# A change to a kernel

A Trainium2 kernel in raw Bass. Each change is traced through the code before it is run; then its result is given, and at the end why.

## The inputs

From the reference program:

~~~python
kernel_name = 'mk_vit_tower_cls_d1_tok_img256_3e24b0'
~~~

The reference program's inputs, by name, type and shape:

~~~text
x: float32 [32, 256, 64, 64]
cls_tok: float32 [1, 1, 256]
L0_tok_ln_q_w: float32 [256]
L0_tok_ln_q_b: float32 [256]
L0_tok_Wq: float32 [256, 256]
L0_tok_ln_kv_w: float32 [256]
L0_tok_ln_kv_b: float32 [256]
L0_tok_Wkv: float32 [512, 256]
L0_tok_proj_w: float32 [256, 256]
L0_tok_proj_b: float32 [256]
L0_attn_W_ih: float32 [256, 256]
L0_attn_W_hh: float32 [256, 256]
L0_attn_b_ih: float32 [256]
L0_attn_b_hh: float32 [256]
L0_ffn_router_w: float32 [8, 256]
L0_ffn_w1: float32 [8, 256, 256]
L0_ffn_b1: float32 [8, 256]
L0_ffn_w2: float32 [8, 256, 256]
L0_ffn_b2: float32 [8, 256]
~~~

## The kernel

This version passes the check below. Parts that the changes do not touch are left out, as marked.

~~~python
from contextlib import ExitStack
import concourse.bass as bass
from concourse import mybir
P = 128
F32 = mybir.dt.float32
F16 = mybir.dt.float16
ALU = mybir.AluOpType
ACT = mybir.ActivationFunctionType
X = mybir.AxisListType.X
B, C, IMG, STRIDE = 32, 256, 64, 4
HEADS, E = 8, 8
NPIX = STRIDE * STRIDE
D = C // HEADS
CC = C // P
TOKS = (IMG // STRIDE) ** 2
UNITS = B * TOKS // P
HALVES = TOKS // P
GP = P // NPIX
G = P // GP
PIX = P * NPIX
XBUF = 4
PT = 64
WSC = 64.0
# ... lines 24 to 30 left out
        self.two = k % 2
    def count(self, per, plus):
        return self.j * (self.width * per) + (self.k * per + plus)
class Unit(Turn):
    width = XBUF
    def __init__(self, j, k):
        super().__init__(j, k)
        self.x = k % XBUF
    def before(self, n=1):
        return Unit(self.j, self.k - n)
class Chunk(Turn):
    width = 2
    def __init__(self, j, k, last=False):
        super().__init__(j, k)
        self.last = last
# ... lines 46 to 51 left out
def wait(eng, sem, unit, per, plus):
    v = unit.count(per, plus)
    if isinstance(v, int) and v <= 0:
        return
    eng.wait_ge(sem, v)
def wait_all(eng, waits):
    values = [(sem, unit.count(per, plus)) for sem, unit, per, plus in waits]
    for _, v in values:
        eng.compute_val(v)
    for sem, v in values:
        if not isinstance(v, int) or v > 0:
# ... lines 63 to 79 stand in the diff
    ctx = ExitStack()
    with ctx:
        def sb(name, shape, dt=F32):
# ... lines 83 to 85 left out
        ident = sb("ident", [P, P])
# ... lines 87 to 101 left out
        pj_s = sb("pj_s", [P, CC, C])
        ih_s = sb("ih_s", [P, CC, C])
        hh_s = sb("hh_s", [P, CC, C])
        qb_row = sb("qb_row", [P, C])
        cvec = sb("cvec", [P, C])
        wk_st = sb("wk_st", [P, HEADS, C], F16)
        eps_c = sb("eps_c", [P, 1])
        held = sb("held", [P, 1])
        half_neg = sb("half_neg", [P, G])
# ... lines 111 to 113 left out
        def sa(name, shape, dt=F32):
            return stage_a.enter_context(nc.sbuf_tensor(name, shape, dt))
# ... lines 116 to 120 left out
        rc = [sa(f"rc{i}", [P, C]) for i in range(XBUF)]
# ... lines 122 to 126 left out
        qsT = sa("qsT", [P, HEADS, P], F16)
        u_s = [sa(f"u{i}", [P, CC, HEADS, P]) for i in range(2)]
# ... lines 129 to 132 left out
        sc2 = sa("sc2", [P, G, HEADS])
# ... lines 134 to 138 left out
        pr = sa("pr", [P, GP, NPIX])
        pc = sa("pc", [P, G, HEADS])
# ... lines 141 to 143 left out
        pdl = sa("pdl", [P, G, HEADS, GP], F16)
# ... lines 145 to 149 left out
        v_e = sa("v_e", [P, G])
        rs_px = [sa(f"rs_px{i}", [P, G]) for i in range(2)]
        qst = sa("qst", [P, 6])
        qmv = sa("qmv", [P, 2])
        qve = sa("qve", [P, 1])
# ... lines 155 to 161 stand in the diff
        h_rs = sa("h_rs", [P, 1])
        xn = sa("xn", [P, C])
        xnT = sa("xnT", [P, CC, P + 1])
        hT = [sa(f"hT{i}", [P, CC, P + 1]) for i in range(2)]
# ... lines 166 to 172 stand in the diff
            z_low pc_split tx_free
            rT_ps q_ps qs_ps u_ps xT_ps s_ps c_ps pt_ps z_ps a_ps at_ps pj_ps nt_ps h_ps ht_ps
            rT_done xT_done u_done z_done ag_done agT_done ex_done xnT_done hT_done
            q_stat q_var q_done q_split qsT_done st_done px_var s_masked s_summed sc_done c_max c_sub
            p_sum p_rec p_done pc_done h_done h_stat h_var xn_done h2_done h2_out""".split()
        s = {n: sem(n) for n in names}
        x_in = [s["x0_in"], s["x1_in"], s["x2_in"], s["x3_in"]]
        stage_wk = x_s[1][:, :, :].rearrange("p c (h n) -> p (c h) n", n=C)[:, 0:HEADS, :]
        stage_wk32 = x_s[1][:, :, :].rearrange("p c (h n) -> p (c h) n", n=C)[:, HEADS:2 * HEADS, :]
# ... lines 182 to 213 left out
        def load_x(sp, u, ahead):
# ... lines 215 to 217 left out
            if not (isinstance(t.j, int) and t.j * XBUF + t.k < 0):
                wait_all(sp, [(s["xT_ps"], t, 8, 8), (s["s_ps"], t, 2, 2), (s["r_done"], t, 1, 1)])
            k = (u.k + ahead) % XBUF
            sp.dma_start(x_s[k][:, :, :], xg[n]).then_inc(x_in[k], 16)
        def wait_x(eng, u):
            eng.wait_ge(x_in[u.x], u.j * 16 + (u.k // XBUF + 1) * 16)
        @block.sync
        def _(sp):
            sp.dma_start(x_s[0][:, :, :], xg[0]).then_inc(x_in[0], 16)
            sync_prep(sp)
            sp.dma_start(x_s[3][:, :, :], xg[3]).then_inc(x_in[3], 16)
            sp.wait_ge(s["w_ready_dve"], 1)
# ... lines 230 to 245 stand in the diff
        @block.gpsimd
        def _(pool):
            pool.memset(avg[:, :], 1.0 / C).then_inc(s["avg_set"], 1)
            pool.memset(half_neg[:, :], -0.5).then_inc(s["avg_set"], 1)
            pool.memset(eps_c[:, :], EPS).then_inc(s["avg_set"], 1)
            for i in range(2):
                pool.memset(hT[i][:, :, :], 0.0).then_inc(s["avg_set"], 1)
            pool.memset(xnT[:, :, :], 0.0).then_inc(s["avg_set"], 1)
            pool.wait_ge(s["avg_set"], 6)
            pool.wait_ge(s["cls_dve"], 3)
            pool.tensor_tensor(crs, cve, half_neg[0:B, 0:1], ALU.pow).then_inc(s["cls_pool"], 1)
            STEPS = CC * P // PT
            def pooling(pool, u, c, q, q0):
                xv = x_s[u.x][:, c, :].rearrange("p (t n) -> p t n", n=NPIX)[:, q * PT:(q + 1) * PT, :]
                base = 3 * q0
                pool.tensor_tensor(add8[:, :, :], xv[:, :, 0:8], xv[:, :, 8:16], ALU.add).then_inc(s["pool_adds"], 1)
                wait(pool, s["pool_adds"], u, 3 * STEPS, base + 1)
                pool.tensor_tensor(add4[:, :, :], add8[:, :, 0:4], add8[:, :, 4:8], ALU.add).then_inc(s["pool_adds"], 1)
                wait(pool, s["pool_adds"], u, 3 * STEPS, base + 2)
                pool.tensor_tensor(add2[:, :, :], add4[:, :, 0:2], add4[:, :, 2:4], ALU.add).then_inc(s["pool_adds"], 1)
                wait(pool, s["pool_adds"], u, 3 * STEPS, base + 3)
                i = pool.tensor_tensor(r_s[u.two][:, c, q * PT:(q + 1) * PT], add2[:, :, 0], add2[:, :, 1], ALU.add)
                if q0 == STEPS - 1:
                    i.then_inc(s["r_done"], 1)
            def pool_part(pool, u, parts):
                for n in parts:
                    if n == 0:
                        wait_x(pool, u)
# ... lines 274 to 283 stand in the diff
                    wait(pool, s["qve_done"], u, 1, 1)
                    pool.tensor_tensor(q_rs[:, :], qve[:, :], half_neg[:, 0:1], ALU.pow).then_inc(s["q_rs_done"], 1)
                if back:
                    wait(pool, s["pc_split"], w, 2, 2)
                    for part, dst in ((pch, pdh), (pcl, pdl)):
                        pool.tensor_tensor(dst[:, :, :, :].rearrange("p g h t -> p (g h) t"),
# ... lines 290 to 316 stand in the diff
        def _(act):
            act.wait_ge(s["consts_in"], 16 * NCONST)
            act.wait_ge(s["avg_set"], 6)
            act.activation(rnn_b[:, 0:1], bih_c[:, 0:1], ACT.Identity, bias=bhh_c[:, 0:1]).then_inc(s["prep_act"], 1)
            act.activation(rnn_b[:, 1:2], bih_c[:, 1:2], ACT.Identity, bias=bhh_c[:, 1:2]).then_inc(s["prep_act"], 1)
            act.wait_ge(s["prep_pe"], 3)
            act.activation(vb_col, MI[0][:, 0:CC], ACT.Copy).then_inc(s["prep_act"], 1)
            act.wait_ge(s["cls_pe"], 1)
            act.activation(xnT[:, :, P:P + 1], MI[1][:, 0:CC * B].rearrange("p (c b) -> p c b", b=B)[:, :, 0:1],
                           ACT.Copy).then_inc(s["w_ready_act"], 1)
            def x_out(act, u, fills):
                for f in fills:
                    wait(act, s["xT_ps"], u, 8, f + 1)
                    act.activation(xTh[u.x][:, 2 * f:2 * f + 2, :],
                                   TX[f % 2][:, :].rearrange("p (g c) -> p g c", c=C), ACT.Copy).then_inc(s["xT_done"], 1)
            def z_out(act, w, fills):
                for f in fills:
                    wait(act, s["z_ps"], w, 4, f + 1)
# ... lines 335 to 385 stand in the diff
            over_slots(act, slot)
        @block.tensor
        def _(pe):
            mm = pe.matmul
# ... lines 390 to 392 left out
            for i, w in ((0, sq), (1, sv)):
                for c in range(CC):
                    last = mm(US[i][:, 0:C], avg[:, :], w[:, c, :], start=(c == 0), stop=(c == CC - 1))
# ... lines 396 to 415 left out
            def x_turn(pe, u, fills):
                for f in fills:
                    wait(pe, s["tx_free"], u, 8, f - 1)
                    for i in range(2):
                        g = 2 * f + i
                        for c in range(CC):
                            last = pe.transpose(TX[f % 2][:, i * C + c * P:i * C + (c + 1) * P],
                                                x_s[u.x][:, c, g * P:(g + 1) * P], ident[:, :])
                    last.then_inc(s["xT_ps"], 1)
            def weigh(pe, w, fills):
                for f in fills:
                    c, half = f // 2, f % 2
# ... lines 428 to 436 stand in the diff
                        g = half * 8 + i
                        o = bank[:, :, i * GP:(i + 1) * GP]
                        hi, lo = xTh[w.x][:, g, c * P:(c + 1) * P], xTl[w.x][:, g, c * P:(c + 1) * P]
                        mm(o, hi, pdh[:, g, :, :], start=True, stop=False)
                        mm(o, hi, pdl[:, g, :, :], start=False, stop=False)
                        last = mm(o, lo, pdh[:, g, :, :], start=False, stop=True)
                    last.then_inc(s["z_ps"], 1)
            def score(pe, v, quarter):
                f = quarter // 2
                if quarter == 0:
                    wait(pe, s["u_done"], v, 4, 4)
                if quarter % 2 == 0:
                    wait(pe, s["s_masked"], v, 2, f)
                for i in range(4 * (quarter % 2), 4 * (quarter % 2) + 4):
                    g = f * 8 + i
                    for c in range(CC):
                        last = mm(US[0][:, i * 64:(i + 1) * 64], x_s[v.x][:, c, g * P:(g + 1) * P],
# ... lines 454 to 500 stand in the diff
                    q16 = MI[1][:, :].bitcast(F16)
                    for h in range(HEADS):
# ... lines 503 to 516 stand in the diff
                        for c in range(CC):
                            wh, wl = wvh[:, c, h * D:(h + 1) * D], wvl[:, c, h * D:(h + 1) * D]
                            mm(o, zh[:, c, h, :], wh, start=(c == 0), stop=False)
# ... lines 520 to 578 stand in the diff
            n = [0]
            def chain(ins):
# ... lines 581 to 584 left out
            for c in range(CC):
                chain(dve.tensor_scalar(sq[:, c, :], raw_q[:, c, :], lq_w[:, c:c + 1], 1.0 / NPIX, ALU.mult, ALU.mult))
                chain(dve.tensor_scalar(sv[:, c, :], raw_v[:, c, :], lkv_w[:, c:c + 1], None, ALU.mult))
            for c in range(CC):
                chain(dve.tensor_scalar(bq_rep[:, c, :], ident[:, :], 0.0, lq_b[:, c:c + 1], ALU.mult, ALU.add))
            chain(dve.tensor_copy(ident16[:, :], ident[:, :]))
            dve.bn_stats(cst, cls_row[:, :]).then_inc(s["cls_dve"], 1)
# ... lines 592 to 594 left out
            dve.tensor_scalar(cve, cmv[:, 1:2], EPS, None, ALU.add).then_inc(s["cls_dve"], 1)
            dve.wait_ge(s["cls_pool"], 1)
            dve.tensor_scalar(cxn, cls_row[:, :], cmv[:, 0:1], crs, ALU.subtract, ALU.mult).then_inc(s["cls_dve"], 1)
# ... lines 598 to 616 left out
            dve.tensor_tensor(cvec[:, :], ZB[1][:, 0:C], projb_row[:, :], ALU.add).then_inc(s["w_ready_dve"], 1)
            def x_low(dve, u, fills):
                for f in fills:
                    wait(dve, s["xT_done"], u, 8, f + 1)
                    dve.tensor_tensor(xTl[u.x][:, 2 * f:2 * f + 2, :].rearrange("p g c -> p (g c)"), TX[f % 2][:, :],
                                      xTh[u.x][:, 2 * f:2 * f + 2, :].rearrange("p g c -> p (g c)"), ALU.subtract)
                    for i in range(2):
                        ins = dve.bn_stats(st[:, 2 * f + i, :], TX[f % 2][:, i * C:(i + 1) * C])
                    ins.then_inc(s["tx_free"], 1)
            def z_out_low(dve, w, fills):
                for f in fills:
                    wait(dve, s["z_done"], w, 4, f + 1)
                    c, half = f // 2, f % 2
                    dve.scalar_tensor_tensor(zl[:, c, :, half * 64:half * 64 + 64], ZB[f % 2][:, :].rearrange("p (h n) -> p h n", n=64),
                                             1.0 / WSC, zh[:, c, :, half * 64:half * 64 + 64], ALU.mult,
                                             ALU.subtract).then_inc(s["z_low"], 1)
            def unmask(dve, v, f):
                wait(dve, s["s_ps"], v, 2, f + 1)
                dve.tensor_tensor(sm[:, :, :], US[0][:, :].rearrange("p (a t) -> p a t", t=GP),
                                  mask[:, :].unsqueeze(1).to_broadcast([P, G // 2 * HEADS, GP]), ALU.mult).then_inc(s["s_masked"], 1)
# ... lines 637 to 644 stand in the diff
                    wait(dve, s["p_sum"], w, 1, 1)
                    dve.reciprocal(rden[:, :], den[:, :]).then_inc(s["p_rec"], 1)
                    wait(dve, s["p_rec"], w, 1, 1)
# ... lines 648 to 662 stand in the diff
                    wait(dve, s["pd_done"], w, 2, 0)
# ... lines 664 to 671 stand in the diff
                                             ALU.add).then_inc(s["q_done"], 1)
                    wait(dve, s["q_done"], u, 1, 1)
                    qv = q_s[:, :].rearrange("p (h d) -> p h d", d=D)
                    dve.tensor_copy(qs[:, :, 0, :], qv).then_inc(s["q_split"], 1)
                    wait(dve, s["q_split"], u, 3, 1)
# ... lines 677 to 717 stand in the diff
                    dve.tensor_reduce(mx[:, :], cv, X, ALU.max).then_inc(s["c_max"], 1)
# ... lines 719 to 731 stand in the diff
                    wait(dve, s["px_ve_done"], u, 2, 2)
                    dve.scalar_tensor_tensor(v_d[:, :], v_b[:, :], C / 4.0, v_b[:, :], ALU.mult, ALU.mult).then_inc(s["px_var"], 1)
                    wait(dve, s["px_var"], u, 3, 1)
                    dve.tensor_tensor(v_a[:, :], v_d[:, :], v_c[:, :], ALU.add).then_inc(s["px_var"], 1)
                    wait(dve, s["px_var"], u, 3, 2)
                    wait(dve, s["rs_px_done"], u, 1, 0)
                    dve.tensor_scalar(v_e[:, :], v_a[:, :], 1.0 / C, EPS, ALU.mult, ALU.add).then_inc(s["px_var"], 1)
            over_slots(dve, slot)
# ... lines 740 to 788 left out
        def _(sp):
# ... lines 790 to 802 left out
            def chunk(sp, ch):
                if ch.last:
                    wait(sp, s["y_done"], ch, YF, E + 1)
                    sp.dma_start(out[:, 0, :], acc[ch.two][0:B, 0, :]).then_inc(out_done[0], 16)
# ... lines 807 to 816 left out
                for i, img in enumerate(imgs):
                    sp.dma_start(out[img, 1:TOKS + 1, :].rearrange("(t p) c -> p t c", p=P),
                                 acc[ch.two][:, i * HALVES:(i + 1) * HALVES, :]).then_inc(out_done[ch.two], 16)
# ... lines 820 to 830 left out
        def wait_h(eng, ch):
            if ch.last:
                eng.wait_ge(s["cls_h"], 1)
            else:
                eng.wait_ge(hc_in[ch.two], ch.j * 16 + (ch.k // 2 + 1) * 16)
        @block2.gpsimd
        def _(pool):
            def prep(pool, ch):
                n, t = ch.rows, ch.tiles
                wait(pool, s["e_ve"], ch, 1, 1)
                pool.tensor_tensor(ers[0:n, 0:t], eve[0:n, 0:t], half_neg[0:n, 0:t], ALU.pow).then_inc(s["e_rs"], 1)
                wait(pool, s["tok_done"], ch, TPC, t)
                stored = (ch.j + ch.k // 2) * (16 * TPC // HALVES)
                if not isinstance(stored, int) or stored > 0:
                    pool.wait_ge(out_done[ch.two], stored)
                pool.tensor_tensor(acc[ch.two][0:n, 0:t, :], hc[ch.two][0:n, 0:t, :], tok[ch.two][0:n, 0:t, :],
                                   ALU.add).then_inc(s["base_done"], 1)
            prep(pool, Chunk(0, 0))
            def chunk(pool, ch):
                if not ch.last:
                    nxt = ch.next()
# ... lines 852 to 854 left out
        def _(act):
            def turned(act, ch):
                for c in range(CC):
                    wait(act, s["tt_ps"], ch, CC, c + 1)
                    act.activation(th[ch.two][:, c, 0:ch.cols], TT[c][:, 0:ch.cols], ACT.Copy).then_inc(s["th_done"], 1)
            def route_exp(act, ch):
                n, t = ch.rows, ch.tiles
                wait(act, s["route"], ch, ROUTE, 2)
                act.activation(small["le"][0:n, 0:t, :], small["ls"][0:n, 0:t, :], ACT.Exp,
                               scale=1.0 / WSC).then_inc(s["le_done"], 1)
            def gates_turned(act, ch):
                wait(act, s["ct_ps"], ch, 1, 1)
                act.activation(cT[:, 0:ch.cols], TT[0][0:E, 0:ch.cols], ACT.Copy).then_inc(s["cT_done"], 1)
            def gelus(act, ch, e):
                for m in range(CC):
                    wait(act, s["l1_ps"], ch, 2 * E, 2 * e + m + 1)
                    for dst, done in ((g32, "g32_done"), (gh, "gh_done")):
                        act.activation(dst[e % 2][:, m, 0:ch.cols], L1[m][:, 0:ch.cols], ACT.Gelu,
                                       bias=b1_s[:, e, m:m + 1], scale=1.0 / WSC).then_inc(s[done], 1)
# ... lines 874 to 889 left out
        def _(pe):
            mm = pe.matmul
# ... lines 892 to 983 left out
        def _(dve):
            def stats(dve, ch):
                n = ch.rows
                wait_h(dve, ch)
                for i in range(ch.tiles):
                    dve.bn_stats(est[0:n, i, :], hc[ch.two][0:n, i, :]).then_inc(s["e_stat"], 1)
# ... lines 990 to 994 left out
                dve.tensor_scalar(eve[0:n, 0:ch.tiles], emv[0:n, 0:ch.tiles, 1], EPS, None, ALU.add).then_inc(s["e_ve"], 1)
            def normal(dve, ch):
                n = ch.rows
                wait(dve, s["e_rs"], ch, 1, 1)
                for i in range(ch.tiles):
                    dve.tensor_scalar(tok[ch.two][0:n, i, :], hc[ch.two][0:n, i, :], emv[0:n, i, 0:1], ers[0:n, i:i + 1],
                                      ALU.subtract, ALU.mult).then_inc(s["tok_done"], 1)
            def low(dve, ch):
                for c in range(CC):
                    wait(dve, s["th_done"], ch, CC, c + 1)
                    dve.tensor_tensor(tl[ch.two][:, c, 0:ch.cols], TT[c][:, 0:ch.cols], th[ch.two][:, c, 0:ch.cols],
                                      ALU.subtract).then_inc(s["tl_done"], 1)
# ... lines 1007 to 1047 left out
            def gelu_low(dve, ch, e):
                for m in range(CC):
                    wait(dve, s["g32_done"], ch, 2 * E, 2 * e + m + 1)
                    wait(dve, s["gh_done"], ch, 2 * E, 2 * e + m + 1)
                    dve.tensor_tensor(gl[e % 2][:, m, 0:ch.cols], g32[e % 2][:, m, 0:ch.cols], gh[e % 2][:, m, 0:ch.cols],
                                      ALU.subtract).then_inc(s["gl_done"], 1)
# ... lines 1054 to 1077 left out
            dve.tensor_scalar(rt32[:, :, :], rt32[:, :, :], WSC, None, ALU.mult).then_inc(s["rt_scaled"], 1)
# ... lines 1079 to 1081 left out
            dve.tensor_tensor(rtl[:, :, :], rt32[:, :, :], rth[:, :, :], ALU.subtract).then_inc(s["rt_lo"], 1)
# ... lines 1083 to 1153 left out
~~~

## The check

Each version is built for the chip and then run in the instruction-level simulator with its race detector on. The run must end, and the outputs must be finite and agree with the reference within bounds. A version can fail by a data race, a semaphore race, a deadlock, NaN or inf, wrong values, a read of memory that it has not written, or a refusal by the build. The simulator fills memory that was never written with NaN and refuses most reads of bytes that still belong to an earlier tile. The race detector takes semaphore waits and drains, with what follows from them, as order. Queue order serves between TensorE's matmuls and transposes, except in the row-tile case below; on another engine it does not order a compute instruction's write after an earlier compute instruction's read, whatever the distance. It also counts as data races, when nothing orders them, two engines on one PSUM bank and 32-partition quadrant, reads included; two matmuls from different row tiles of one tiling mode into one bank and quadrant; and two Pool instructions in which different Q7 cores both read or both write the same 16 partitions, the cores being counted from each operand's start partition. A wait on an engine's compute instruction covers its earlier compute instructions. Most reads of SBUF or PSUM bytes last written under another tensor's name are refused, padding included.

## Change 1, to the kernel above

~~~diff
--- before.py
+++ after.py
@@ -63,17 +63,16 @@
             eng.wait_ge(sem, v)
 def over_slots(eng, slot, spare=0):
     last = UNITS // XBUF - 1
+    for k in range(XBUF):
+        slot(eng, Unit(0, k), True, k >= 1, k >= 2, k >= 3)
+    with eng.Fori(0, last - spare) as j:
+        for k in range(XBUF, 2 * XBUF):
+            slot(eng, Unit(j, k), True, True, True, True)
+    for n in range(spare):
+        for k in range(XBUF, 2 * XBUF):
+            slot(eng, Unit(last - spare + n, k), True, True, True, True)
     for k in range(3):
-        slot(eng, Unit(0, k), True, k >= 1, k >= 2)
-    with eng.Fori(0, last - spare) as j:
-        for k in range(3, XBUF + 3):
-            slot(eng, Unit(j, k), True, True, True)
-    for n in range(spare):
-        for k in range(3, XBUF + 3):
-            slot(eng, Unit(last - spare + n, k), True, True, True)
-    slot(eng, Unit(last, 3), True, True, True)
-    slot(eng, Unit(last, 4), False, True, True)
-    slot(eng, Unit(last, 5), False, False, True)
+        slot(eng, Unit(last, XBUF + k), False, k < 1, k < 2, True)
 def vit_tower(nc, xg, cls_tok, ln_q_w, ln_q_b, wqT, ln_kv_w, ln_kv_w_col, ln_kv_b, wk, wvT, projT, proj_b,
               wihT, whhT, b_ih, b_hh, routerT, w1, b1, w2, b2, ident_in, mask_in, iota_in, out):
     h2_dram = nc.dram_tensor("h2_dram", [UNITS, P, C], F32, kind="Internal").ap()
@@ -155,7 +154,7 @@
         q_rs = sa("q_rs", [P, 1])
         ag = sa("ag", [P, C])
         agT = sa("agT", [P, CC, P])
-        h_s = [sa(f"h{i}", [P, C]) for i in range(2)]
+        h_s = sa("h_s", [P, C])
         hst = sa("hst", [P, 6])
         hmv = sa("hmv", [P, 2])
         hve = sa("hve", [P, 1])
@@ -166,7 +165,6 @@
         h2 = sa("h2", [P, C])
         pbank = [ctx.enter_context(nc.psum_tensor(f"bank{i}", [P, 512], F32)) for i in range(8)]
         TX, US, ZB, MI = pbank[0:2], pbank[2:4], pbank[4:6], pbank[6:8]
-        UB = [US[1], ZB[0], ZB[1], US[1]]
         names = """consts_in wk_in cls_in prep_in x0_in x1_in x2_in x3_in
             avg_set prep_pe prep_act prep_dve prep_pool cls_pe cls_dve cls_act cls_pool w_ready_dve w_ready_act
             pool_adds r_done qve_done q_rs_done rc_done px_ve_done rs_px_done h_rs_done pd_done clsH_done hve_done
@@ -230,16 +228,16 @@
             sp.wait_ge(s["w_ready_act"], 1)
             for n in (1, 2):
                 sp.dma_start(x_s[n][:, :, :], xg[n]).then_inc(x_in[n], 16)
-            def slot(sp, u, front, mid, back):
-                v, w = u.before(), u.before(2)
+            def slot(sp, u, front, mid, back, end):
+                v, z = u.before(), u.before(3)
                 if mid:
                     t = v.j * XBUF + v.k
                     if not isinstance(t, int) or t + XBUF < UNITS:
                         load_x(sp, v, XBUF)
-                if back:
-                    n = w.j * XBUF + w.k
+                if end:
+                    n = z.j * XBUF + z.k
                     n = n if isinstance(n, int) else sp.snap(n, min_val=0, max_val=UNITS - 1)
-                    wait_all(sp, [(s["h2_done"], w, 1, 1)])
+                    wait_all(sp, [(s["h2_done"], z, 1, 1)])
                     sp.dma_start(h2_dram[n], h2[:, :]).then_inc(s["h2_out"], 16)
             over_slots(sp, slot, 1)
             sp.wait_ge(s["h2_out"], 16 * UNITS)
@@ -274,10 +272,13 @@
                         wait(pool, s["q_ps"], u, 1, -1)
                     pooling(pool, u, n // (P // PT), n % (P // PT), n)
             pool_part(pool, Unit(0, 0), range(STEPS))
-            def slot(pool, u, front, mid, back):
-                v, w = u.before(), u.before(2)
+            def slot(pool, u, front, mid, back, end):
+                v, w, z = u.before(), u.before(2), u.before(3)
                 nxt = Unit(u.j, u.k + 1)
                 more = front and not (isinstance(u.j, int) and u.j * XBUF + u.k + 1 >= UNITS)
+                if mid:
+                    wait(pool, s["px_var"], v, 3, 3)
+                    pool.tensor_tensor(rs_px[v.two][:, :], v_e[:, :], half_neg[:, :], ALU.pow).then_inc(s["rs_px_done"], 1)
                 if front:
                     wait(pool, s["q_var"], u, 1, 1)
                     pool.tensor_tensor(qve[:, :], qmv[:, 1:2], eps_c[:, :], ALU.add).then_inc(s["qve_done"], 1)
@@ -290,27 +291,22 @@
                                            part[:, :, :].rearrange("p g h -> p (g h)").unsqueeze(2).to_broadcast([P, G * HEADS, GP]),
                                            mask16[:, :].unsqueeze(1).to_broadcast([P, G * HEADS, GP]),
                                            ALU.mult).then_inc(s["pd_done"], 1)
-                if mid:
-                    wait(pool, s["px_var"], v, 3, 3)
-                    pool.tensor_tensor(rs_px[v.two][:, :], v_e[:, :], half_neg[:, :], ALU.pow).then_inc(s["rs_px_done"], 1)
                 if front:
                     wait(pool, s["rT_done"], u, 1, 1)
                     if isinstance(u.j, int) and u.j * XBUF + u.k == 0:
                         pool.wait_ge(s["w_ready_dve"], 1)
-                    wait(pool, s["h_done"], u, 1, -2)
+                    wait(pool, s["h_done"], u, 1, -3)
                     pool.tensor_tensor(rc[u.x][:, :], rT[:, :], cvec[:, :], ALU.add).then_inc(s["rc_done"], 1)
-                if more:
-                    pool_part(pool, nxt, range(0, STEPS // 2))
-                if back:
-                    wait(pool, s["h_var"], w, 1, 1)
+                if end:
+                    wait(pool, s["h_var"], z, 1, 1)
                     pool.tensor_tensor(hve[:, :], hmv[:, 1:2], eps_c[:, :], ALU.add).then_inc(s["hve_done"], 1)
-                    wait(pool, s["hve_done"], w, 1, 1)
+                    wait(pool, s["hve_done"], z, 1, 1)
                     pool.tensor_tensor(h_rs[:, :], hve[:, :], half_neg[:, 0:1], ALU.pow).then_inc(s["h_rs_done"], 1)
                 if more:
-                    pool_part(pool, nxt, range(STEPS // 2, STEPS))
-                if back and w.two == 0:
-                    wait(pool, s["hT_done"], w, 2, 2)
-                    b = w.j * HALVES + w.k // HALVES
+                    pool_part(pool, nxt, range(STEPS))
+                if end and z.two == 0:
+                    wait(pool, s["hT_done"], z, 2, 2)
+                    b = z.j * HALVES + z.k // HALVES
                     pool.tensor_copy(clsH[:, :, bass.ds(b, 1)], hT[0][:, :, P:P + 1]).then_inc(s["clsH_done"], 1)
             over_slots(pool, slot)
         @block.scalar
@@ -335,51 +331,66 @@
                     c, half = f // 2, f % 2
                     act.activation(zh[:, c, :, half * 64:half * 64 + 64], ZB[f % 2][:, :].rearrange("p (h n) -> p h n", n=64),
                                    ACT.Copy, scale=1.0 / WSC).then_inc(s["z_done"], 1)
-            def slot(act, u, front, mid, back):
-                v, w = u.before(), u.before(2)
+            def u_out(act, u, f):
+                wait(act, s["u_ps"], u, 4, f + 1)
+                if f == 0:
+                    wait(act, s["s_ps"], u, 2, -2)
+                c, hh = f // 2, f % 2
+                act.activation(u_s[u.two][:, c, hh * 4:hh * 4 + 4, :].rearrange("p h t -> p (h t)"),
+                               US[1][:, :], ACT.Copy, scale=C ** -0.5 / WSC).then_inc(s["u_done"], 1)
+            def slot(act, u, front, mid, back, end):
+                v, w, z = u.before(), u.before(2), u.before(3)
+                if end:
+                    wait(act, s["a_ps"], z, 1, 1)
+                    act.activation(ag[:, :], MI[0][:, 0:C], ACT.Copy, scale=1.0 / WSC).then_inc(s["ag_done"], 1)
                 if front:
                     wait(act, s["rT_ps"], u, 1, 1)
                     wait(act, s["rc_done"], u, 1, 0)
                     act.activation(rT[:, :], MI[1][:, 0:C], ACT.Copy, scale=1.0 / NPIX).then_inc(s["rT_done"], 1)
-                    x_out(act, u, [0, 1, 2])
-                if back:
-                    z_out(act, w, [0, 1])
-                if front:
+                    x_out(act, u, [0])
+                if end:
+                    wait(act, s["at_ps"], z, 1, 1)
+                    act.activation(agT[:, :, :].rearrange("p c t -> p (c t)"), MI[1][:, C:2 * C], ACT.Copy).then_inc(s["agT_done"], 1)
+                if front:
+                    x_out(act, u, [1, 2])
                     wait(act, s["qs_ps"], u, 1, 1)
                     act.activation(qsT[:, :, :].rearrange("p h t -> p (h t)"), MI[1][:, :].bitcast(F16),
                                    ACT.Copy).then_inc(s["qsT_done"], 1)
                     x_out(act, u, [3])
-                if back:
-                    z_out(act, w, [2, 3])
-                    wait(act, s["a_ps"], w, 1, 1)
-                    act.activation(ag[:, :], MI[0][:, 0:C], ACT.Copy, scale=1.0 / WSC).then_inc(s["ag_done"], 1)
-                if front:
-                    x_out(act, u, [4])
-                    for f in range(4):
-                        wait(act, s["u_ps"], u, 4, f + 1)
-                        c, hh = f // 2, f % 2
-                        act.activation(u_s[u.two][:, c, hh * 4:hh * 4 + 4, :].rearrange("p h t -> p (h t)"),
-                                       UB[f][:, :], ACT.Copy, scale=C ** -0.5 / WSC).then_inc(s["u_done"], 1)
-                if back:
-                    wait(act, s["at_ps"], w, 1, 1)
-                    act.activation(agT[:, :, :].rearrange("p c t -> p (c t)"), MI[1][:, 0:C], ACT.Copy).then_inc(s["agT_done"], 1)
-                if front:
-                    x_out(act, u, [5, 6])
-                if back:
-                    wait(act, s["nt_ps"], w, 1, 1)
+                if end:
+                    wait(act, s["nt_ps"], z, 1, 1)
                     act.activation(xnT[:, :, 0:P], MI[1][:, 0:C].rearrange("p (c t) -> p c t", t=P),
                                    ACT.Copy).then_inc(s["xnT_done"], 1)
-                    wait(act, s["h_ps"], w, 1, 1)
-                    n = P + 1 if w.two == 0 else P
-                    if w.two == 0:
-                        b = w.j * HALVES + w.k // HALVES
+                if front:
+                    x_out(act, u, [4])
+                    u_out(act, u, 0)
+                    x_out(act, u, [5])
+                if back:
+                    z_out(act, w, [0])
+                if end:
+                    wait(act, s["h_ps"], z, 1, 1)
+                    n = P + 1 if z.two == 0 else P
+                    if z.two == 0:
+                        b = z.j * HALVES + z.k // HALVES
                         if not (isinstance(b, int) and b == 0):
                             act.wait_ge(s["clsH_done"], b)
                     for m in range(CC):
-                        act.activation(hT[w.two][:, m, 0:n], MI[0][:, m * 256:m * 256 + n], ACT.Tanh,
+                        act.activation(hT[z.two][:, m, 0:n], MI[0][:, m * 256:m * 256 + n], ACT.Tanh,
                                        bias=rnn_b[:, m:m + 1]).then_inc(s["hT_done"], 1)
+                if back:
+                    z_out(act, w, [1])
+                if front:
+                    u_out(act, u, 1)
+                    x_out(act, u, [6])
+                if back:
+                    z_out(act, w, [2])
+                if front:
+                    u_out(act, u, 2)
+                if back:
+                    z_out(act, w, [3])
                 if front:
                     x_out(act, u, [7])
+                    u_out(act, u, 3)
                 if mid:
                     wait(act, s["c_sub"], v, 1, 1)
                     act.activation(ex[:, :, :], lg[:, :, :], ACT.Exp).then_inc(s["ex_done"], 1)
@@ -428,9 +439,7 @@
                     if f == 0:
                         wait(pe, s["pd_done"], w, 2, 2)
                         wait(pe, s["tx_free"], w, 8, 8)
-                    elif f == 1:
-                        wait(pe, s["h2_done"], w, 1, 0)
-                    else:
+                    elif f >= 2:
                         wait(pe, s["z_low"], w, 4, f - 1)
                     bank = ZB[f % 2][:, :].rearrange("p (h n) -> p h n", n=64)
                     for i in range(8):
@@ -454,47 +463,65 @@
                                   u_s[v.two][:, c, :, g * GP:(g + 1) * GP], start=(c == 0), stop=(c == CC - 1))
                 if quarter % 2:
                     last.then_inc(s["s_ps"], 1)
-            def project(pe, u, w, f):
+            def project(pe, u, f):
                 if f == 0:
                     wait(pe, s["qsT_done"], u, 1, 1)
-                    wait(pe, s["u_done"], u, 4, 0)
-                elif f == 3:
-                    wait(pe, s["u_done"], u, 4, 1)
-                else:
-                    wait(pe, s["z_low"], w, 4, f + 2)
+                wait(pe, s["u_done"], u, 4, f)
                 c, hh = f // 2, f % 2
                 for i in range(4):
                     h = hh * 4 + i
-                    last = mm(UB[f][:, i * P:(i + 1) * P], wk_st[:, h, c * P:(c + 1) * P], qsT[:, h, :],
+                    last = mm(US[1][:, i * P:(i + 1) * P], wk_st[:, h, c * P:(c + 1) * P], qsT[:, h, :],
                               start=True, stop=True)
                 last.then_inc(s["u_ps"], 1)
-            def slot(pe, u, front, mid, back):
-                v, w = u.before(), u.before(2)
+            def recur(pe, z):
+                n = P + 1 if z.two == 0 else P
+                for m in range(CC):
+                    o = MI[0][:, m * 256:m * 256 + n]
+                    for c in range(CC):
+                        mm(o, hh_s[:, c, m * P:(m + 1) * P], hT[z.two][:, c, 0:n], start=(c == 0), stop=False)
+                    if m == 0:
+                        wait(pe, s["xnT_done"], z, 1, 1)
+                    for c in range(CC):
+                        last = mm(o, ih_s[:, c, m * P:(m + 1) * P], xnT[:, c, 0:n], start=False, stop=(c == CC - 1))
+                last.then_inc(s["h_ps"], 1)
+            def slot(pe, u, front, mid, back, end):
+                v, w, z = u.before(), u.before(2), u.before(3)
                 if front:
                     wait_x(pe, u)
+                    x_turn(pe, u, [0])
                     wait(pe, s["r_done"], u, 1, 1)
-                    wait(pe, s["xnT_done"], w, 1, 0)
                     for c in range(CC):
                         last = pe.transpose(MI[1][:, c * P:(c + 1) * P], r_s[u.two][:, c, :], ident[:, :])
                     last.then_inc(s["rT_ps"], 1)
-                    x_turn(pe, u, [0])
-                if back:
-                    wait(pe, s["p_done"], w, 1, 1)
-                    pe.transpose(ZB[0][:, 0:P], pr[:, :, :].rearrange("p t n -> p (t n)"), ident[:, :]).then_inc(s["pt_ps"], 1)
+                if end:
+                    wait(pe, s["ag_done"], z, 1, 1)
+                    wait(pe, s["h2_done"], z, 1, 0)
+                    for c in range(CC):
+                        last = pe.transpose(MI[1][:, C + c * P:C + (c + 1) * P], ag[:, c * P:(c + 1) * P], ident[:, :])
+                    last.then_inc(s["at_ps"], 1)
                 if mid:
                     score(pe, v, 0)
                 if front:
                     x_turn(pe, u, [1])
-                    wait(pe, s["hT_done"], w, 2, 0)
+                if back:
+                    wait(pe, s["p_done"], w, 1, 1)
+                    pe.transpose(ZB[1][:, 0:P], pr[:, :, :].rearrange("p t n -> p (t n)"), ident[:, :]).then_inc(s["pt_ps"], 1)
+                if mid:
+                    score(pe, v, 1)
+                if front:
+                    x_turn(pe, u, [2])
                     for c in range(CC):
                         last = mm(MI[0][:, 0:C], r_s[u.two][:, c, :], wq_s[:, c, :], start=(c == 0), stop=(c == CC - 1))
                     last.then_inc(s["q_ps"], 1)
+                if end:
+                    wait(pe, s["agT_done"], z, 1, 1)
+                    for c in range(CC):
+                        last = mm(MI[0][:, C:2 * C], agT[:, c, :], pj_s[:, c, :], start=(c == 0), stop=(c == CC - 1))
+                    last.then_inc(s["pj_ps"], 1)
+                if front:
+                    x_turn(pe, u, [3])
                 if mid:
-                    score(pe, v, 1)
-                if front:
-                    x_turn(pe, u, [2])
-                if back:
-                    weigh(pe, w, [0, 1])
+                    score(pe, v, 2)
                 if front:
                     wait(pe, s["q_split"], u, 3, 3)
                     wait(pe, s["rT_done"], u, 1, 1)
@@ -503,14 +530,52 @@
                         last = pe.transpose(q16[:, h * P:(h + 1) * P], qs[:, h, :, :].rearrange("p a d -> p (a d)"),
                                             ident16[:, :])
                     last.then_inc(s["qs_ps"], 1)
-                    x_turn(pe, u, [3])
-                if back:
-                    weigh(pe, w, [2, 3])
+                    x_turn(pe, u, [4])
                 if mid:
-                    score(pe, v, 2)
+                    score(pe, v, 3)
+                if end:
+                    wait(pe, s["xn_done"], z, 1, 1)
+                    if front:
+                        wait(pe, s["qsT_done"], u, 1, 1)
+                    for c in range(CC):
+                        last = pe.transpose(MI[1][:, c * P:(c + 1) * P], xn[:, c * P:(c + 1) * P], ident[:, :])
+                    last.then_inc(s["nt_ps"], 1)
+                if front:
+                    project(pe, u, 0)
+                    x_turn(pe, u, [5])
+                if back:
+                    weigh(pe, w, [0])
+                if end:
+                    if front:
+                        wait(pe, s["q_done"], u, 1, 1)
+                    recur(pe, z)
+                if back:
+                    weigh(pe, w, [1])
+                if front:
+                    project(pe, u, 1)
+                    x_turn(pe, u, [6])
+                if back:
+                    weigh(pe, w, [2])
+                if front:
+                    project(pe, u, 2)
+                if back:
+                    weigh(pe, w, [3])
+                if end:
+                    wait(pe, s["hT_done"], z, 2, 2)
+                    for c in range(CC):
+                        last = pe.transpose(MI[1][:, C + c * P:C + (c + 1) * P], hT[z.two][:, c, 0:P], ident[:, :])
+                    last.then_inc(s["ht_ps"], 1)
+                if mid:
+                    wait(pe, s["sc_done"], v, 1, 1)
+                    if back:
+                        wait(pe, s["z_low"], w, 4, 3)
+                    pe.transpose(ZB[0][:, 0:P], sc2[:, :, :].rearrange("p g h -> p (g h)"), ident[:, :]).then_inc(s["c_ps"], 1)
+                if front:
+                    x_turn(pe, u, [7])
+                    project(pe, u, 3)
                 if back:
                     wait(pe, s["z_low"], w, 4, 4)
-                    if front:
+                    if front and not end:
                         wait(pe, s["q_done"], u, 1, 1)
                     for h in range(HEADS):
                         o = MI[0][:, h * D:(h + 1) * D]
@@ -520,59 +585,6 @@
                             mm(o, zh[:, c, h, :], wl, start=False, stop=False)
                             last = mm(o, zl[:, c, h, :], wh, start=False, stop=(c == CC - 1))
                     last.then_inc(s["a_ps"], 1)
-                if front:
-                    x_turn(pe, u, [4])
-                    for f in range(4):
-                        project(pe, u, w, f)
-                if back:
-                    wait(pe, s["ag_done"], w, 1, 1)
-                    if front:
-                        wait(pe, s["qsT_done"], u, 1, 1)
-                    for c in range(CC):
-                        last = pe.transpose(MI[1][:, c * P:(c + 1) * P], ag[:, c * P:(c + 1) * P], ident[:, :])
-                    last.then_inc(s["at_ps"], 1)
-                if front:
-                    x_turn(pe, u, [5])
-                if back:
-                    wait(pe, s["agT_done"], w, 1, 1)
-                    for c in range(CC):
-                        last = mm(MI[0][:, 0:C], agT[:, c, :], pj_s[:, c, :], start=(c == 0), stop=(c == CC - 1))
-                    last.then_inc(s["pj_ps"], 1)
-                if mid:
-                    score(pe, v, 3)
-                if front:
-                    x_turn(pe, u, [6])
-                if back:
-                    wait(pe, s["xn_done"], w, 1, 1)
-                    for c in range(CC):
-                        last = pe.transpose(MI[1][:, c * P:(c + 1) * P], xn[:, c * P:(c + 1) * P], ident[:, :])
-                    last.then_inc(s["nt_ps"], 1)
-                    n = P + 1 if w.two == 0 else P
-                    for m in range(CC):
-                        o = MI[0][:, m * 256:m * 256 + n]
-                        for c in range(CC):
-                            mm(o, hh_s[:, c, m * P:(m + 1) * P], hT[w.two][:, c, 0:n], start=(c == 0), stop=False)
-                        if m == 0:
-                            wait(pe, s["xnT_done"], w, 1, 1)
-                        for c in range(CC):
-                            last = mm(o, ih_s[:, c, m * P:(m + 1) * P], xnT[:, c, 0:n], start=False, stop=(c == CC - 1))
-                    last.then_inc(s["h_ps"], 1)
-                if mid:
-                    wait(pe, s["sc_done"], v, 1, 1)
-                    if front:
-                        wait(pe, s["u_done"], u, 4, 2)
-                    elif back:
-                        wait(pe, s["z_low"], w, 4, 4)
-                    pe.transpose(ZB[0][:, 0:P], sc2[:, :, :].rearrange("p g h -> p (g h)"), ident[:, :]).then_inc(s["c_ps"], 1)
-                if front:
-                    x_turn(pe, u, [7])
-                if back:
-                    wait(pe, s["hT_done"], w, 2, 2)
-                    if front:
-                        wait(pe, s["u_done"], u, 4, 3)
-                    for c in range(CC):
-                        last = pe.transpose(ZB[1][:, c * P:(c + 1) * P], hT[w.two][:, c, 0:P], ident[:, :])
-                    last.then_inc(s["ht_ps"], 1)
             over_slots(pe, slot)
         @block.vector
         def _(dve):
@@ -637,8 +649,8 @@
                 wait(dve, s["s_masked"], v, 2, f + 1)
                 dve.tensor_reduce(sc[:, f * 8:f * 8 + 8, :].rearrange("p g h -> p (g h)"), sm[:, :, :], X,
                                   ALU.add).then_inc(s["s_summed"], 1)
-            def slot(dve, u, front, mid, back):
-                v, w = u.before(), u.before(2)
+            def slot(dve, u, front, mid, back, end):
+                v, w, z = u.before(), u.before(2), u.before(3)
                 if back:
                     wait(dve, s["ex_done"], w, 1, 1)
                     dve.tensor_reduce(den[:, :], ex[:, :, :], X, ALU.add).then_inc(s["p_sum"], 1)
@@ -648,15 +660,17 @@
                     dve.tensor_tensor(pr[:, :, :], ex[:, :, :], rden[:, :].unsqueeze(2).to_broadcast([P, GP, NPIX]),
                                       ALU.mult).then_inc(s["p_done"], 1)
                 if front:
+                    x_low(dve, u, [0])
                     wait(dve, s["rT_done"], u, 1, 1)
                     dve.bn_stats(qst[:, :], rT[:, :]).then_inc(s["q_stat"], 1)
                     wait(dve, s["qve_done"], u, 1, 0)
                     wait(dve, s["q_stat"], u, 1, 1)
                     dve.memset(held[:, :], 0.0)
                     dve.bn_aggr(qmv[:, :], qst[:, :]).then_inc(s["q_var"], 1)
+                    x_low(dve, u, [1])
                 if back:
                     wait(dve, s["pt_ps"], w, 1, 1)
-                    dve.scalar_tensor_tensor(pc[:, :, :], ZB[0][:, 0:P].rearrange("p (g h) -> p g h", h=HEADS), WSC,
+                    dve.scalar_tensor_tensor(pc[:, :, :], ZB[1][:, 0:P].rearrange("p (g h) -> p g h", h=HEADS), WSC,
                                              rs_px[w.two][:, :].unsqueeze(2).to_broadcast([P, G, HEADS]), ALU.mult,
                                              ALU.mult).then_inc(s["pc_done"], 1)
                     wait(dve, s["pc_done"], w, 1, 1)
@@ -664,8 +678,10 @@
                     dve.tensor_copy(pch[:, :, :], pc[:, :, :]).then_inc(s["pc_split"], 1)
                     wait(dve, s["pc_split"], w, 2, 1)
                     dve.tensor_tensor(pcl[:, :, :], pc[:, :, :], pch[:, :, :], ALU.subtract).then_inc(s["pc_split"], 1)
-                if front:
-                    x_low(dve, u, [0, 1])
+                if mid:
+                    unmask(dve, v, 0)
+                if front:
+                    x_low(dve, u, [2])
                     wait(dve, s["q_ps"], u, 1, 1)
                     wait(dve, s["q_rs_done"], u, 1, 1)
                     dve.scalar_tensor_tensor(q_s[:, :], MI[0][:, 0:C], q_rs[:, 0:1], qb_row[:, :], ALU.mult,
@@ -677,41 +693,37 @@
                     dve.tensor_tensor(qs[:, :, 1, :], qv, qs[:, :, 0, :], ALU.subtract).then_inc(s["q_split"], 1)
                     wait(dve, s["q_split"], u, 3, 2)
                     dve.tensor_copy(qs[:, :, 2:4, :], qs[:, :, 0:2, :]).then_inc(s["q_split"], 1)
-                if mid:
-                    unmask(dve, v, 0)
-                if front:
-                    x_low(dve, u, [2])
-                if back:
-                    z_out_low(dve, w, [0, 1])
-                if front:
-                    x_low(dve, u, [3])
-                if back:
-                    z_out_low(dve, w, [2, 3])
-                if front:
-                    x_low(dve, u, [4, 5])
-                if back:
-                    wait(dve, s["pj_ps"], w, 1, 1)
-                    wait(dve, s["rc_done"], w, 1, 1)
-                    dve.tensor_tensor(h_s[w.two][:, :], MI[0][:, 0:C], rc[w.x][:, :], ALU.add).then_inc(s["h_done"], 1)
-                    wait(dve, s["h_done"], w, 1, 1)
-                    dve.bn_stats(hst[:, :], h_s[w.two][:, :]).then_inc(s["h_stat"], 1)
-                    wait(dve, s["hve_done"], w, 1, 0)
-                    wait(dve, s["h_stat"], w, 1, 1)
+                if end:
+                    wait(dve, s["pj_ps"], z, 1, 1)
+                    wait(dve, s["rc_done"], z, 1, 1)
+                    dve.tensor_tensor(h_s[:, :], MI[0][:, C:2 * C], rc[z.x][:, :], ALU.add).then_inc(s["h_done"], 1)
+                    wait(dve, s["h_done"], z, 1, 1)
+                    dve.bn_stats(hst[:, :], h_s[:, :]).then_inc(s["h_stat"], 1)
+                    wait(dve, s["hve_done"], z, 1, 0)
+                    wait(dve, s["h_stat"], z, 1, 1)
                     dve.memset(held[:, :], 0.0)
                     dve.bn_aggr(hmv[:, :], hst[:, :]).then_inc(s["h_var"], 1)
+                if front:
+                    x_low(dve, u, [3])
+                    x_low(dve, u, [4])
+                if end:
+                    wait(dve, s["h_rs_done"], z, 1, 1)
+                    dve.tensor_scalar(xn[:, :], h_s[:, :], hmv[:, 0:1], h_rs[:, 0:1], ALU.subtract,
+                                      ALU.mult).then_inc(s["xn_done"], 1)
                 if mid:
                     unmask(dve, v, 1)
-                if back:
-                    wait(dve, s["h_rs_done"], w, 1, 1)
-                    dve.tensor_scalar(xn[:, :], h_s[w.two][:, :], hmv[:, 0:1], h_rs[:, 0:1], ALU.subtract,
-                                      ALU.mult).then_inc(s["xn_done"], 1)
-                if mid:
                     wait(dve, s["s_summed"], v, 2, 2)
                     wait(dve, s["rs_px_done"], v, 1, 1)
                     dve.tensor_tensor(sc2[:, :, :], sc[:, :, :], rs_px[v.two][:, :].unsqueeze(2).to_broadcast([P, G, HEADS]),
                                       ALU.mult).then_inc(s["sc_done"], 1)
                 if front:
+                    x_low(dve, u, [5])
+                if back:
+                    z_out_low(dve, w, [0, 1])
+                if front:
                     x_low(dve, u, [6])
+                if back:
+                    z_out_low(dve, w, [2, 3])
                 if mid:
                     wait(dve, s["c_ps"], v, 1, 1)
                     cv = ZB[0][:, 0:P].rearrange("p (t n) -> p t n", n=NPIX)
@@ -719,13 +731,12 @@
                     wait(dve, s["c_max"], v, 1, 1)
                     dve.tensor_tensor(lg[:, :, :], cv, mx[:, :].unsqueeze(2).to_broadcast([P, GP, NPIX]),
                                       ALU.subtract).then_inc(s["c_sub"], 1)
+                if end:
+                    wait(dve, s["ht_ps"], z, 1, 1)
+                    wait(dve, s["h2_out"], z, 16, 0)
+                    dve.tensor_tensor(h2[:, :], MI[1][:, C:2 * C], h_s[:, :], ALU.add).then_inc(s["h2_done"], 1)
                 if front:
                     x_low(dve, u, [7])
-                if back:
-                    wait(dve, s["ht_ps"], w, 1, 1)
-                    wait(dve, s["h2_out"], w, 16, 0)
-                    dve.tensor_tensor(h2[:, :], ZB[1][:, 0:C], h_s[w.two][:, :], ALU.add).then_inc(s["h2_done"], 1)
-                if front:
                     wait(dve, s["tx_free"], u, 8, 8)
                     dve.tensor_tensor(v_b[:, :], st[:, :, 1], st[:, :, 4], ALU.subtract).then_inc(s["px_ve_done"], 1)
                     dve.tensor_tensor(v_c[:, :], st[:, :, 2], st[:, :, 5], ALU.add).then_inc(s["px_ve_done"], 1)
~~~

### Trace

1. Hunks in order.
- `over_slots`: four flags; slots 0-3 static, a loop over k = 4..7, and a three-slot tail.
- `h_s` becomes one buffer, and `UB` goes.
- sync: h2 is stored for z = u-3.
- pool: `rs_px` moves earlier, `h_done` becomes -3, and the h and `clsH` work goes to z.
- scalar: new order of `ag`, `rT`, `x_out`, `agT`, `xnT`, `u_out`, `hT`. `agT` reads MI[1][C:2C], and all four u fills read US[1].
- tensor: `project` writes US[1] only. `at` goes to MI[1][C:2C], `pj` to MI[0][C:2C], `pt` to ZB[1], and `ht` to MI[1][C:2C].
- vector: reads follow those moves, with z work between the x fills.

2. Slot numbering. UNITS = 32*256/128 = 64, so last = 15. Static slots are units 0..3. The loop gives j*4+k from 4 to 63, and the tail gives 64, 65, 66 with front off. The tail flags are mid only at 64, back at 64 and 65, and end at all three. Every unit gets front, mid, back and end once. For sync, spare = 1 unrolls the last trip so that `t + XBUF < UNITS` is testable there. The first slot with end is Unit(0, 3), where z = 0. The indexing is sound.

3. US[1] with four fills. `project` f waits `u_done` at 4k+f, so each earlier read by ACT is over. ACT waits `u_ps` f+1. The next unit's f = 0 waits 4k. This bank is handed back and forth properly.

4. ZB[1] for `pt`. PE writes it after `p_done` of w. The previous slot's reads by `z_out_low` were waited for through `z_low` 4,4 before `a_ps`. DVE reads it for `pc`. `weigh` f = 1 comes after f = 0, which waited for `pd_done`, and that follows `pc_split` and so the read. For `c_ps` in ZB[0], the wait at `z_low` 3 covers fills 0 and 2, both in ZB[0]. The next use of ZB[0] follows `ex_done`, `p_done` and `pd_done`. Ordered.

5. `h_s` as a single buffer. `h_s` of z is written after the previous slot's h2, which read it on the same engine. DVE queue order alone is not enough, so a wait chain is needed. PE waits `h2_done` z,1,0 before `at`; then come `at_ps`, `agT_done` and `pj_ps`, and DVE waits `pj_ps`. That chain covers it.

6. MI[1] in slot 3. Is the half-bank split enough? PE issues the `rT` transposes into `MI[1][:, c * P:(c + 1) * P]` and then runs `wait(pe, s["ag_done"], z, 1, 1)`. The `h2_done` wait is for 0 and is dropped here. It next writes `MI[1][:, C + c * P:C + (c + 1) * P]`.
ACT runs `ag` (incrementing `ag_done` to 1), then waits `rT_ps` 4 and reads `MI[1][:, 0:C]` into `rT`. `ag_done` is incremented before the `rT` read, so it says nothing about that read. No `rT_done` wait stands before `at`; the one PE has comes later, before the qs transposes. ACT reaches `at_ps` only after the `rT` read, but that does not hold PE back.
A bank is 512 fp32 columns, so columns 0:256 and 256:512 are one bank on the same quadrants. The Trainium skill's PSUM page says that two engines on one bank and quadrant collide even at disjoint columns. This pair is unordered, and both accesses are reached in slot 3.

7. MI[0] in slot 3. PE writes q into `MI[0][:, 0:C]` and increments `q_ps`. It then waits only `agT_done` and writes `pj` into `MI[0][:, C:2 * C]`. DVE, once `q_ps` is 4, reads `MI[0][:, 0:C]` for `q_s`. PE waits for `q_done` or `q_split` only afterwards. `agT_done` comes from ACT, which at that point has waited `at_ps` and not the `q_s` read. `x_turn` fill 2 waits `tx_free` fill 0, which is earlier on DVE. This is a second unordered bank pair.

8. The slot boundary on MI[1]. h2 of slot u-1 reads `MI[1][:, C:2 * C]` on DVE before `x_low` 7. At slot u, PE fill 0 waits `tx_free` 8k-1, which is fill 6 and precedes h2. `r_done` comes from Pool, which does not wait for that h2. The `rT` write is therefore unordered with it as well, though the `h2_done` wait follows only two instructions later.

9. Does slot 3 finish? On DVE the order is `h_s`, `bn_aggr`, `x_low` 3, `x_low` 4, then `xn`. `x_low` 4 waits `xT_done` 8*3+5 = 29. ACT has `x_out` 3 (count 28), then `wait(act, s["nt_ps"], z, 1, 1)`, and only then `x_out(act, u, [4])`. PE's `nt` transposes wait `xn_done`. `xn` stands after `x_low` 4 on DVE.
So DVE waits for ACT, ACT for PE, and PE for DVE. Could another path supply xT 29 or nt 1? Each semaphore has this single source. Slot 3 hangs on every schedule.

10. Which is met first? Step 6's pair is executed at the head of slot 3. Both ACT's `rT` read and PE's `at` write must be over before ACT can finish `agT`, which precedes `nt_ps`. Step 7's pair is also over before DVE reaches `x_low` 4, because `q_s` and the `pj_ps` wait come earlier. The races are thus met before the cycle closes, provided the detector speaks at the access and not at the end of the run.

11. Other places. `rc` waits `h_done` u-3 with four buffers: rc[u.x] was last read by unit u-4, whose h is counted by then, so it is sound. `recur` waits `q_done` before rewriting MI[0], and its writes follow `xn_done` and so the `pj` read. `nt` waits `qsT_done`. New PSUM operands are reads by ACT or DVE, fp32 transposes and matmul outputs (`pj`, `project`), all legal.

12. Weighing. Two faults are certain from slot 3 on: unordered use of one PSUM bank (MI[1] by `at` against `rT`, MI[0] by `pj` against `q_s`), and the later three-engine cycle through `x_low` 4, `nt_ps` and `xn_done`. The bank conflicts come earlier in the same slot, so the forecast is a data race, with the deadlock as the rival outcome.

Verdict before the run: it fails with a data race (chance of passing: 2 in 100).

### Result

The version failed with a data race.

~~~text
PsumBankConflict: PSUM bank conflict (core 0): Activation READ(bank7) and the earlier PE WRITE(bank7) both use PSUM bank 7, partitions 0-31, and nothing orders them: the earlier instruction is PE instruction #413 and engine Activation is only synchronized with PE instructions through #411.
Prior Instruction I-1838 :  PE Matmult out=[dt.float32@bank7_set+384:[[512, 128], [1, 128]]] in=[dt.float32@ident_set:[[128, 128], [1, 128]], dt.float32@ag_set+128:[[256, 128], [1, 128]]] start_tensor_calc=True stop_tensor_calc=True is_transpose=True tile_size=(128, 128) tile_position=(0, 0)  update:S[at_ps]++1
Current Instruction I-905 : ACT Activation wait:S[rc_done]>=3 out=[dt.float32@rT_set:[[256, 128], [1, 256]]] in=[dt.float32@bank7_set:[[512, 128], [1, 256]], 0, 0.0625, 0] func=ActivationFunctionType.Copy  update:S[rT_done]++1
~~~

## Trying a fix

Step 6: PE #413 is the second `at` transpose, column 384 of bank7 = `MI[1]`; ACT's `rT` read, at `rc_done` 3, knows PE only through #411, the last `rT` transpose. Waits also close steps 7 and 8; a reorder cures step 9; Pool's unit 63 wrongly prepares unit 64.

~~~diff
--- before.py
+++ after.py
@@ -309,5 +309,5 @@
                     b = z.j * HALVES + z.k // HALVES
                     pool.tensor_copy(clsH[:, :, bass.ds(b, 1)], hT[0][:, :, P:P + 1]).then_inc(s["clsH_done"], 1)
-            over_slots(pool, slot)
+            over_slots(pool, slot, 1)
         @block.scalar
         def _(act):
@@ -491,4 +491,5 @@
                     x_turn(pe, u, [0])
                     wait(pe, s["r_done"], u, 1, 1)
+                    wait(pe, s["h2_done"], z, 1, 0)
                     for c in range(CC):
                         last = pe.transpose(MI[1][:, c * P:(c + 1) * P], r_s[u.two][:, c, :], ident[:, :])
@@ -496,4 +497,6 @@
                 if end:
                     wait(pe, s["ag_done"], z, 1, 1)
+                    if front:
+                        wait(pe, s["rT_done"], u, 1, 1)
                     wait(pe, s["h2_done"], z, 1, 0)
                     for c in range(CC):
@@ -516,4 +519,6 @@
                 if end:
                     wait(pe, s["agT_done"], z, 1, 1)
+                    if front:
+                        wait(pe, s["q_done"], u, 1, 1)
                     for c in range(CC):
                         last = mm(MI[0][:, C:2 * C], agT[:, c, :], pj_s[:, c, :], start=(c == 0), stop=(c == CC - 1))
@@ -706,9 +711,10 @@
                 if front:
                     x_low(dve, u, [3])
-                    x_low(dve, u, [4])
                 if end:
                     wait(dve, s["h_rs_done"], z, 1, 1)
                     dve.tensor_scalar(xn[:, :], h_s[:, :], hmv[:, 0:1], h_rs[:, 0:1], ALU.subtract,
                                       ALU.mult).then_inc(s["xn_done"], 1)
+                if front:
+                    x_low(dve, u, [4])
                 if mid:
                     unmask(dve, v, 1)
~~~

The waits order both halves of `MI[1]` and `MI[0]`, across the slot boundary too. With `xn` ahead of `x_low` 4, `nt_ps` can come. `spare` 1 makes Pool's unit 63 static, so `more` is false and no wait for `x_in[0]` at 272 remains, where the loads give 256. Each added wait names work that precedes it in every queue. The left-out preparation, and its use of the banks before the earlier `x_turn` 0, is the main risk. Chance of passing: 83 in 100.

The patched version passed the check.

The pass confirms that the patched version meets the checked rules; it was not run on a chip. The patch cures the fault: PE now waits for ACT's `rT` read before the `at` transposes write `MI[1]`, and for DVE's `q_s` read before `pj` writes `MI[0]`. It gives up the overlap of the `at` transposes with the `rT` copy and of `pj` with the `q_s` read. No run tested the waits for steps 7 and 8, the `xn` reorder or Pool's `spare` alone.

## Why change 1 failed

The columns are disjoint, but 512 fp32 columns are one bank. The rule is in the check and on the Trainium skill's PSUM page: two engines on one bank and quadrant must be ordered.

Before the change, the `at` transposes in a slot with `front` waited for `qsT_done`. They stood behind the qs transposes too, which wait for `rT_done`, so ACT's read was over.

A chip is exposed too: the skill gives a hardware error and mostly wrong data for a colliding read when the accesses overlap. Whether they overlap here was not run.

The trace in hindsight. The forecast was right. Step 6 decided it, with the exact pair and slot. The result settles step 10's proviso that the detector speaks at the access.

Step 2 is false in "The indexing is sound". Pool ran `over_slots(pool, slot)` without a spare trip, so `more` stayed true at unit 63. `pool_part` for unit 64 then waits `x_in[0]` for 14*16 + 48 = 272, while 16 loads give 256: Pool would hang (not run). The patched version has `over_slots(pool, slot, 1)`.

The faults of steps 7, 8 and 9 (not run) are also gone: `q_done` is waited before `pj`, `h2_done` before the `rT` transposes, and `xn` now stands ahead of `x_low` 4 on DVE.

To carry over. When a change puts two live results in the two halves of one PSUM bank, check that any two accesses by different engines to that bank and a common 32-partition quadrant are ordered, whichever comes first and reads included. When the loop's slots are regrouped, test every guard that needs an integer `j` at the last loop trip.
